# A change to a kernel

A Trainium2 kernel in Tile for eight cores. Each change is traced through the code before it is run; then its result is given, and at the end why.

## The inputs

From the reference program:

~~~python
kernel_name = 'mk_seq_preln_d1_jaxref_r8_515cb0'
~~~

The reference program's inputs, by name, type and shape, before any split over the cores:

~~~text
L0_attn_x: bfloat16 [8, 512, 256]
L0_attn_Wq: bfloat16 [256, 256]
L0_attn_bq: bfloat16 [256]
L0_attn_Wk: bfloat16 [64, 256]
L0_attn_bk: bfloat16 [64]
L0_attn_Wv: bfloat16 [64, 256]
L0_attn_bv: bfloat16 [64]
L0_attn_Wo: bfloat16 [256, 256]
L0_attn_bo: bfloat16 [256]
L0_ffn_gate_w: bfloat16 [64, 256]
L0_ffn_gu_w: bfloat16 [64, 128, 256]
L0_ffn_dp_w: bfloat16 [64, 256, 64]
L0_ffn_sh_gate_w: bfloat16 [64, 256]
L0_ffn_sh_up_w: bfloat16 [64, 256]
L0_ffn_sh_down_w: bfloat16 [256, 64]
L0_ffn_sh_gate1_w: bfloat16 [1, 256]
~~~

## The kernel

This version passes the check below.

~~~python
import contextlib
import numpy as np
import ml_dtypes
from concourse import mybir
import concourse.bass as bass
from concourse.libnrt import (
    PhysicalAddress,
    get_dma_mask_from_physical,
    logical_to_physical_core_id,
)
BF = mybir.dt.bfloat16
F32 = mybir.dt.float32
ACT = mybir.ActivationFunctionType
ALU = mybir.AluOpType
AX = mybir.AxisListType
ALL = ("core_a", "core_b", "hbm")
GROUPS = [list(range(8))]
T = 512
NEG = -1e30
HEADROOM = 75.0
L_MIN = 1e-29
def input_shard_spec():
    return {
        "L0_attn_x": (ALL, None, None),
        "L0_ffn_gu_w": (ALL, None, None),
        "L0_ffn_dp_w": (ALL, None, None),
    }
def _consts():
    ident = np.eye(128, dtype=np.float32)
    r = np.arange(128)
    perm = ((r[:, None] // 32 == r[None, :] // 32) & (r[:, None] % 16 == r[None, :] % 16)).astype(np.float32)
    src = np.concatenate([np.arange(16), np.arange(8, 16), np.arange(0, 8)])
    selq = np.zeros((128, 4, 2, 32), np.float32)
    selk = np.zeros((128, 4, 32), np.float32)
    for a in range(32):
        for j in range(4):
            selk[16 * j + src[a], j, a] = 1.0
            for g in range(4):
                if j < 2:
                    selq[64 * j + 16 * g + src[a], g, j, a] = 1.0
    fold = perm * (r[None, :] % 32 < 16)
    aug = (r[:, None] % 32 - 16 == np.arange(4)[None, :]).astype(np.float32)
    kone = -aug.sum(1, keepdims=True)
    first = (r[:, None] // 32 == r[None, :] // 32) & (r[:, None] % 32 < 16)
    seln = np.stack([first * aug[None, :, g] for g in range(4)], 1)
    mask_t = np.where(r[None, :] > r[:, None], NEG, 0.0)
    mats = np.concatenate([ident, selq.reshape(128, 256), selk.reshape(128, 128), aug, kone], 1)
    mats2 = np.concatenate([perm, fold, mask_t, mask_t.T, seln.reshape(128, 512), seln.sum(1) * 1.046875], 1)
    d = np.arange(8, dtype=np.float32)
    theta = (10000.0 ** (-2.0 * d / 16.0)).astype(np.float32)
    ang = np.arange(1, T + 1, dtype=np.float32)[None, :] * theta[:, None]
    cos = np.cos(ang)
    sin = np.sin(ang)
    cs = np.tile(np.concatenate([cos, cos, -sin, sin], 0), (4, 1))
    b = ml_dtypes.bfloat16
    return mats.astype(b), mats2.astype(b), cs.astype(b)
def kernel(tc, ins, outs):
    nc = tc.nc
    out = outs[0]
    mats_np, mats2_np, cs_np = _consts()
    mats_d = nc.inline_tensor(mats_np, name="kmats")
    mats2_d = nc.inline_tensor(mats2_np, name="kmats2")
    cs_d = nc.inline_tensor(cs_np, name="kcs")
    with contextlib.ExitStack() as es:
        pool = es.enter_context(tc.tile_pool(name="sb", bufs=1))
        work = es.enter_context(tc.tile_pool(name="wk", bufs=3))
        psum = es.enter_context(tc.tile_pool(name="ps", bufs=1, space=bass.MemoryType.PSUM))
        dram = es.enter_context(tc.tile_pool(name="dr", bufs=1, space=bass.MemoryType.DRAM))
        ET = mybir.EngineType
        def ps_tile(tag, shape, dt=F32):
            return psum.tile(shape, dt, tag=tag, name=tag, bufs={"gu": 3, "S": 3, "av": 1, "acc": 1}[tag])
        x = pool.tile([128, 4, 256], BF, name="x")
        xs = ins["L0_attn_x"].rearrange("o (c p) h -> p (o c) h", p=128)
        mats = pool.tile([128, 517], BF, name="mats")
        mats2 = pool.tile([128, 1152], BF, name="mats2")
        wq_n = pool.tile([128, 2, 256], BF, name="wq_n")
        wkv_n = pool.tile([64, 2, 256], BF, name="wkv_n")
        b_n = pool.tile([128, 3], BF, name="b_n")
        cs = pool.tile([128, T], BF, name="cs")
        gu_n = pool.tile([128, 8, 256], BF, name="gu_n")
        dp_n = pool.tile([128, 2, 8, 64], BF, name="dp_n")
        wo_n = pool.tile([128, 2, 256], BF, name="wo_n")
        gt_n = pool.tile([65, 256], BF, name="gt_n")
        sh_n = pool.tile([128, 256], BF, name="sh_n")
        sd_n = pool.tile([128, 2, 64], BF, name="sd_n")
        bvb = pool.tile([128, 64], BF, name="bvb")
        bob = pool.tile([128, 256], BF, name="bob")
        gus = ins["L0_ffn_gu_w"].rearrange("e i h -> i e h")
        nc.sync.dma_start(out=x[:], in_=xs)
        nc.scalar.dma_start(out=mats[:], in_=mats_d[:, :])
        nc.sync.dma_start(out=wq_n[:], in_=ins["L0_attn_Wq"].rearrange("(c p) h -> p c h", p=128))
        nc.scalar.dma_start(out=wkv_n[:, 0], in_=ins["L0_attn_Wk"][:, :])
        nc.scalar.dma_start(out=wkv_n[:, 1], in_=ins["L0_attn_Wv"][:, :])
        nc.sync.dma_start(out=gu_n[:, 0:4], in_=gus[:, 0:4])
        nc.scalar.dma_start(out=cs[:], in_=cs_d[:, :])
        nc.scalar.dma_start(out=mats2[:], in_=mats2_d[:, :])
        nc.sync.dma_start(out=gu_n[:, 4:8], in_=gus[:, 4:8])
        for ht in range(2):
            nc.sync.dma_start(
                out=dp_n[:, ht], in_=ins["L0_ffn_dp_w"][:, 128 * ht : 128 * ht + 128].rearrange("e p i -> p e i")
            )
        nc.gpsimd.dma_start(out=b_n[:, 0:2], in_=ins["L0_attn_bq"].rearrange("(c p) -> p c", p=128))
        nc.gpsimd.dma_start(out=b_n[0:64, 2:3], in_=ins["L0_attn_bk"][:].unsqueeze(1))
        nc.gpsimd.dma_start(out=bvb[:], in_=ins["L0_attn_bv"][:].partition_broadcast(128))
        nc.sync.dma_start(out=wo_n[:], in_=ins["L0_attn_Wo"].rearrange("(c p) h -> p c h", p=128))
        nc.sync.dma_start(out=bob[:], in_=ins["L0_attn_bo"][:].partition_broadcast(128))
        nc.sync.dma_start(out=gt_n[0:64], in_=ins["L0_ffn_gate_w"][:, :])
        nc.sync.dma_start(out=gt_n[64:65], in_=ins["L0_ffn_sh_gate1_w"][:, :])
        nc.sync.dma_start(out=sh_n[0:64], in_=ins["L0_ffn_sh_gate_w"][:, :])
        nc.sync.dma_start(out=sh_n[64:128], in_=ins["L0_ffn_sh_up_w"][:, :])
        nc.sync.dma_start(out=sd_n[:], in_=ins["L0_ffn_sh_down_w"].rearrange("(two p) i -> p two i", two=2))
        land = pool.tile([128, 8, 4, 256], BF, name="land")
        landf = land[:].rearrange("p a b c -> p (a b c)").bitcast(F32)
        nc.vector.memset(landf[:, 0:2400], 0.0)
        nc.gpsimd.memset(landf[:, 2400:4096], 0.0)
        mhalf = pool.tile([128, 1], F32, name="mhalf")
        nc.gpsimd.memset(mhalf[:], -0.5)
        va = pool.tile([128, 4, 4, 17], BF, name="va")
        nc.gpsimd.memset(va[:, :, :, 16:17], 1.0)
        ident = mats[:, 0:128]
        selq = mats[:, 128:384]
        selk = mats[0:64, 384:512]
        perm = mats2[:, 0:128]
        fold = mats2[:, 128:256]
        late_q = mats2[:, 256:384]
        late_k = mats2[:, 384:512]
        seln = mats2[:, 512:1024]
        selkn = mats2[:, 1024:1152]
        augc = pool.tile([128, 5], F32, name="augc")
        kone = augc[:, 4:5]
        mps = [pool.tile([128, 532], BF, name=f"mp{i}") for i in range(2)]
        for t in mps:
            nc.gpsimd.memset(t[:], 0.0)
        def transpose(dst_ps, src, k):
            nc.tensor.transpose(dst_ps, src, ident[0:k, 0:k])
        wg_m = [pool.tile([128, 1024], BF, name=f"wg_m{i}") for i in range(2)]
        wd_m = pool.tile([128, 1024], BF, name="wd_m")
        wg = [pool.tile([128, 8, 1024], BF, name=f"wg{i}") for i in range(2)]
        wd = pool.tile([128, 8, 1024], BF, name="wd")
        cc = es.enter_context(
            tc.collective(replica_groups=GROUPS, shared_outs=[wg[0][:], wg[1][:], wd[:], land[:]], sems=7)
        )
        def bcast(k, dst, src):
            inc = cc.remote_dma_broadcast_einops(dst[:], src[:], remote_sem=cc.sems[k], repeat="R p f -> S p R f")
            cc.wait_inc(cc.sems[k], inc, acquire=[dst[:]])
        def prep_gu(half):
            ps = ps_tile("gu", [128, 2, 2, 2, 2, 64], BF)
            for prl in range(2):
                for kt in range(2):
                    for e2 in range(2):
                        transpose(ps[:, prl, kt, :, e2, :], gu_n[:, 4 * half + 2 * prl + e2, kt * 128 : kt * 128 + 128], 128)
            pf = ps[:].rearrange("p a b c d e -> p (a b c d e)")
            nc.scalar.copy(wg_m[half][:, 0:512], pf[:, 0:512])
            nc.vector.tensor_copy(wg_m[half][:, 512:1024], pf[:, 512:1024])
            bcast(half, wg[half], wg_m[half])
        def prep_dp():
            ps = ps_tile("gu", [128, 4, 2, 128], BF)
            for pr in range(4):
                for tw in range(2):
                    transpose(ps[:, pr, tw], dp_n[:, tw, 2 * pr : 2 * pr + 2].rearrange("p a b -> p (a b)"), 128)
            pf = ps[:].rearrange("p a b c -> p (a b c)")
            nc.scalar.copy(wd_m[:, 0:512], pf[:, 0:512])
            nc.vector.tensor_copy(wd_m[:, 512:1024], pf[:, 512:1024])
            bcast(2, wd, wd_m)
        xb = pool.tile([128, 4, 256], F32, name="xb")
        xhT = pool.tile([128, 2, T], BF, name="xhT")
        xh1 = pool.tile([128, 4, 256], BF, name="xh1")
        mv1 = pool.tile([128, 4, 2], F32, name="mv1")
        rs1 = pool.tile([128, 4], F32, name="rs1")
        def ln1_stats(i0, i1):
            for i in range(i0, i1):
                st = work.tile([128, 6], F32, name="st")
                nc.vector.bn_stats(st[:], x[:, i])
                nc.vector.bn_aggr(mv1[:, i], st[:])
            n = i1 - i0
            ve = work.tile([128, 4], F32, name="ve1", bufs=2)
            nc.vector.tensor_scalar(ve[:, 0:n], mv1[:, i0:i1, 1], 1e-5, None, ALU.add)
            nc.gpsimd.tensor_tensor(rs1[:, i0:i1], ve[:, 0:n], mhalf[:].to_broadcast([128, n]), ALU.pow)
        def ln1(i):
            nc.vector.tensor_scalar(xh1[:, i], x[:, i], mv1[:, i, 0:1], rs1[:, i : i + 1], ALU.subtract, ALU.mult)
            ps = ps_tile("S", [128, 2, 128], BF)
            for kt in range(2):
                transpose(ps[:, kt], xh1[:, i, kt * 128 : (kt + 1) * 128], 128)
            nc.scalar.copy(xhT[:, :, i * 128 : (i + 1) * 128], ps[:])
        wqT = pool.tile([128, 2, 4, 128], BF, name="wqT")
        wkvT = pool.tile([128, 2, 192], BF, name="wkvT")
        bqk = pool.tile([128, 5], F32, name="bqk")
        def prep_qkv():
            nc.scalar.copy(augc[:], mats[:, 512:517])
            for kt in range(2):
                ps = ps_tile("S", [128, 4, 2, 64])
                for ot in range(2):
                    nc.tensor.matmul(
                        ps[:, :, ot], wq_n[:, ot, kt * 128 : kt * 128 + 128], selq, start=True, stop=True,
                        skip_group_check=True,
                    )
                wf = wqT[:, kt].rearrange("p a b -> p (a b)")
                pf = ps[:].rearrange("p a b c -> p (a b c)")
                if kt == 0:
                    nc.scalar.copy(wf, pf)
                else:
                    nc.vector.tensor_copy(wf, pf)
            ps = ps_tile("av", [128, 2, 192])
            for kt in range(2):
                sl = slice(kt * 128, kt * 128 + 128)
                nc.tensor.matmul(ps[:, kt, 0:128], wkv_n[:, 0, sl], selk, start=True, stop=True, skip_group_check=True)
                nc.tensor.matmul(
                    ps[:, kt, 128:192], wkv_n[:, 1, sl], ident[0:64, 0:64], start=True, stop=True, skip_group_check=True
                )
            nc.scalar.copy(wkvT[:], ps[:])
            ps = ps_tile("acc", [128, 5])
            for g in range(4):
                for ot in range(2):
                    nc.tensor.matmul(
                        ps[64 * ot : 64 * ot + 64, g : g + 1], selq[:, 64 * g : 64 * g + 64], b_n[:, ot : ot + 1],
                        start=True, stop=True, skip_group_check=True,
                    )
            nc.tensor.matmul(ps[:, 4:5], selk, b_n[0:64, 2:3], start=True, stop=True, skip_group_check=True)
            nc.vector.tensor_copy(bqk[:], ps[:])
        qT = pool.tile([128, 4, T], BF, name="qT")
        kT = pool.tile([128, T], BF, name="kT")
        kaug = pool.tile([128, T], BF, name="kaug")
        k32 = pool.tile([128, T], BF, name="k32")
        ksq = pool.tile([128, T], BF, name="ksq")
        qaug = pool.tile([128, 4, T], BF, name="qaug")
        def k_copies(t0, t1):
            sl = slice(t0, t1)
            ps = ps_tile("S", [128, t1 - t0])
            nc.tensor.matmul(ps[:], perm, k32[:, sl], start=True, stop=True)
            nc.scalar.copy(kT[:, sl], ps[:])
        def qkv(t0, t1, norms):
            n = t1 - t0
            sl = slice(t0, t1)
            ps = ps_tile("S", [128, n])
            for kt in range(2):
                nc.tensor.matmul(ps[:], wkvT[:, kt, 0:128], xhT[:, kt, sl], start=kt == 0, stop=kt == 1)
            nc.vector.scalar_tensor_tensor(k32[:, sl], ps[:], bqk[:, 4:5], cs[:, sl], ALU.add, ALU.mult)
            nc.scalar.activation(ksq[:, sl], ps[:], ACT.Square, bias=bqk[:, 4:5])
            yield
            sq = work.tile([128, 4, 384], BF, name="sq", bufs=1) if norms else None
            for g in range(4):
                pq = ps_tile("gu", [128, n])
                for kt in range(2):
                    nc.tensor.matmul(pq[:], wqT[:, kt, g], xhT[:, kt, sl], start=kt == 0, stop=kt == 1)
                nc.vector.scalar_tensor_tensor(qT[:, g, sl], pq[:], bqk[:, g : g + 1], cs[:, sl], ALU.add, ALU.mult)
                if norms:
                    nc.scalar.activation(sq[:, g, 0:n], pq[:], ACT.Square, bias=bqk[:, g : g + 1])
                if g == 0:
                    if not norms:
                        k_copies(t0, t1)
                    ps = ps_tile("S", [128, n])
                    nc.tensor.matmul(ps[:], fold, k32[:, sl], start=True, stop=True)
                    nc.scalar.activation(kaug[:, sl], ps[:], ACT.Identity, bias=kone)
                yield
            for i in range(t0 // 128, t1 // 128):
                pv = ps_tile("S", [128, 64])
                for kt in range(2):
                    nc.tensor.matmul(
                        pv[:], xhT[:, kt, i * 128 : (i + 1) * 128], wkvT[:, kt, 128:192], start=kt == 0, stop=kt == 1
                    )
                nc.vector.tensor_tensor(
                    va[:, i, :, 0:16],
                    pv[:].rearrange("p (j d) -> p j d", j=4),
                    bvb[:].rearrange("p (j d) -> p j d", j=4),
                    ALU.add,
                )
            yield
            if not norms:
                return
            nk = ps_tile("S", [128, 4, 128])
            nc.tensor.matmul(nk[:].rearrange("p a b -> p (a b)"), selkn, ksq[:], start=True, stop=True)
            km = work.tile([128, 4], F32, name="km", bufs=1)
            nc.vector.tensor_reduce(km[:], nk[:], AX.X, ALU.max)
            for i in range(1, 4):
                nc.vector.tensor_tensor(km[:, i : i + 1], km[:, i : i + 1], km[:, i - 1 : i], ALU.max)
            nq = ps_tile("S", [128, 3, 128])
            for g in range(4):
                nc.tensor.matmul(
                    nq[:].rearrange("p a b -> p (a b)"), seln[:, 128 * g : 128 * g + 128], sq[:, g], start=g == 0,
                    stop=g == 3,
                )
            b2 = work.tile([128, 3, 128], F32, name="b2", bufs=1)
            nc.vector.tensor_tensor(b2[:], nq[:], km[:, 1:4].unsqueeze(2).to_broadcast([128, 3, 128]), ALU.mult)
            c = [(s_ / 2 - 4 * HEADROOM, 0.5 / s_) for s_ in (400.0, 800.0, 1600.0)]
            u1 = work.tile([128, 3, 128], F32, name="u1", bufs=1)
            u2 = work.tile([128, 3, 128], F32, name="u2", bufs=1)
            nc.vector.tensor_scalar(u1[:], b2[:], c[0][1], c[0][0] - c[1][0], ALU.mult, ALU.add)
            nc.vector.scalar_tensor_tensor(u2[:], b2[:], c[1][1], u1[:], ALU.mult, ALU.min)
            yield
            nc.vector.tensor_scalar(u1[:], u2[:], c[1][0] - c[2][0], None, ALU.add)
            nc.vector.scalar_tensor_tensor(u2[:], b2[:], c[2][1], u1[:], ALU.mult, ALU.min)
            sh = work.tile([128, 3, 128], BF, name="sh", bufs=1)
            nc.vector.tensor_scalar(sh[:], u2[:], c[2][0], 0.0, ALU.add, ALU.max)
            yield
            for g in range(4):
                pf = ps_tile("S", [128, n])
                nc.tensor.matmul(pf[:], fold, qT[:, g, sl], start=True, stop=True)
                nc.vector.scalar_tensor_tensor(
                    qaug[:, g, sl], sh[:].rearrange("p a b -> p (a b)"), augc[:, g : g + 1], pf[:], ALU.mult, ALU.add
                )
                yield
        wsm = pool.tile([128, 2, 450], BF, name="wsm")
        sdT = pool.tile([64, 256], BF, name="sdT")
        def prep_small():
            ps = ps_tile("acc", [128, 2, 450], BF)
            for kt in range(2):
                sl = slice(kt * 128, (kt + 1) * 128)
                for ot in range(2):
                    transpose(ps[:, kt, ot * 128 : (ot + 1) * 128], wo_n[:, ot, sl], 128)
                transpose(ps[:, kt, 256:384], sh_n[:, sl], 128)
                transpose(ps[:, kt, 384:449], gt_n[:, sl], 65)
            nc.scalar.copy(wsm[:, :, 0:449], ps[:, :, 0:449])
            ps = ps_tile("S", [64, 2, 128], BF)
            for tw in range(2):
                transpose(ps[:, tw], sd_n[:, tw], 128)
            nc.vector.tensor_copy(sdT[:], ps[:].rearrange("p a b -> p (a b)"))
        woT = wsm[:, :, 0:256]
        shT = wsm[:, :, 256:384]
        gtT = wsm[:, :, 384:449]
        def true_max(i):
            q_sl = slice(i * 128, (i + 1) * 128)
            L = (i + 1) * 128
            nh = (4, 2, 1, 1)[i]
            mx = work.tile([128, 16], F32, name="mx", bufs=2)
            order = [(g, j) for g in range(0, 4, nh) for j in range(4)]
            for b0 in range(0, len(order), 3):
                batch = [(g, j, ps_tile("S", [128, nh, L])) for g, j in order[b0 : b0 + 3]]
                for h in range(nh):
                    for g, j, S in batch:
                        rows = slice(32 * j, 32 * j + 32)
                        nc.tensor.matmul(
                            S[:, h], qT[rows, g + h, q_sl], kT[rows, 0:L], start=h == 0, stop=False,
                            skip_group_check=True,
                        )
                for g, j, S in batch:
                    nc.tensor.matmul(
                        S[:, :, i * 128 : L], late_k, ident.unsqueeze(1).to_broadcast([128, nh, 128]),
                        start=False, stop=True, skip_group_check=True,
                    )
                    nc.vector.tensor_reduce(mx[:, 4 * j + g : 4 * j + g + nh], S[:], AX.X, ALU.max)
                yield
            mp = mps[i % 2]
            nc.vector.tensor_scalar(
                mp[:, 16:532].rearrange("p (g r) -> p g r", r=129)[:, :, 0:128:32],
                mx[:].rearrange("p (j g) -> p g j", g=4), 1.0, None, ALU.mult,
            )
            pm = ps_tile("S", [128, 4, 128])
            nc.tensor.matmul(pm[:], fold, qT[:, :, q_sl], start=True, stop=False, skip_group_check=True)
            for g in range(4):
                nc.tensor.matmul(
                    pm[:, g], mp[:, g * 128 : (g + 1) * 128], ident, start=False, stop=g == 3, skip_group_check=True
                )
            nc.scalar.copy(qaug[:, :, q_sl], pm[:])
            yield
        yall = pool.tile([128, 4, 16, 16], BF, name="yall")
        lall = pool.tile([128, 4, 16], F32, name="lall")
        def attention(i):
            q_sl = slice(i * 128, (i + 1) * 128)
            av = ps_tile("av", [128, 16, 17])
            def weigh(kt, j, P):
                for g in range(4):
                    nc.tensor.matmul(
                        av[:, 4 * j + g], P[:, g], va[:, kt, j],
                        start=(kt == i and j == 0 and g == 0), stop=(kt == 0), skip_group_check=True,
                    )
            prev = []
            units = [(kt, j) for kt in range(i, -1, -1) for j in range(4)]
            for b0 in range(0, len(units), 3):
                batch = [(kt, j, ps_tile("S", [128, 4, 128])) for kt, j in units[b0 : b0 + 3]]
                PT = work.tile([128, 3, 4, 128], BF, name="PT", bufs=4)
                for kt, j, S in batch:
                    rows = slice(32 * j, 32 * j + 32)
                    nc.tensor.matmul(
                        S[:], kaug[rows, kt * 128 : (kt + 1) * 128], qaug[rows, :, q_sl], start=True, stop=kt != i,
                        skip_group_check=True,
                    )
                for u, (kt, j, S) in enumerate(batch):
                    if kt == i:
                        nc.tensor.matmul(
                            S[:], late_q, ident.unsqueeze(1).to_broadcast([128, 4, 128]),
                            start=False, stop=True, skip_group_check=True,
                        )
                    nc.scalar.activation(PT[:, u], S[:], ACT.Exp, scale=0.25)
                for p in prev:
                    weigh(*p)
                prev = [(kt, j, PT[:, u]) for u, (kt, j, S) in enumerate(batch)]
                yield
            for p in prev:
                weigh(*p)
            nc.vector.tensor_scalar(lall[:, i], av[:, :, 16], 1e-30, None, ALU.max)
            rl = work.tile([128, 16], F32, name="rl")
            nc.vector.reciprocal(rl[:], lall[:, i])
            nc.vector.tensor_tensor(
                yall[:, i], av[:, :, 0:16], rl[:].unsqueeze(2).to_broadcast([128, 16, 16]), ALU.mult
            )
            yield
        x1 = pool.tile([128, 4, 256], F32, name="x1")
        x2T = pool.tile([128, 2, T], BF, name="x2T")
        wTd = dram.tile([4, 66, 128], BF, name="wTd")
        wb = [
            (pool.tile([128, 32, 128], BF, name=f"wb{k}"), pool.tile([64, 128], BF, name=f"wbs{k}")) for k in range(3)
        ]
        def post(i, wscale):
            pt = ps_tile("S", [128, 2, 128], BF)
            yf = yall[:, i].rearrange("p a b -> p (a b)")
            for c in range(2):
                transpose(pt[:, c], yf[:, c * 128 : (c + 1) * 128], 128)
            yT = work.tile([128, 2, 128], BF, name="yT")
            nc.scalar.copy(yT[:], pt[:])
            yield
            po = ps_tile("S", [128, 256])
            for c in range(2):
                nc.tensor.matmul(po[:], yT[:, c], woT[:, c], start=c == 0, stop=c == 1)
            nc.vector.tensor_tensor(x1[:, i], po[:], xb[:, i], ALU.add)
            xh = work.tile([128, 256], BF, name="xh")
            st = work.tile([128, 6], F32, name="st")
            nc.vector.bn_stats(st[:], x1[:, i])
            mv = work.tile([128, 2], F32, name="mv")
            nc.vector.bn_aggr(mv[:], st[:])
            ve = work.tile([128, 1], F32, name="ve")
            nc.vector.tensor_scalar(ve[:], mv[:, 1:2], 1e-5, None, ALU.add)
            rs = work.tile([128, 1], F32, name="rs")
            nc.gpsimd.tensor_tensor(rs[:], ve[:], mhalf[:], ALU.pow)
            yield
            nc.vector.tensor_scalar(xh[:], x1[:, i], mv[:, 0:1], rs[:], ALU.subtract, ALU.mult)
            yield
            pt = ps_tile("S", [128, 2, 128], BF)
            for c in range(2):
                transpose(pt[:, c], xh[:, c * 128 : (c + 1) * 128], 128)
            nc.scalar.copy(x2T[:, :, i * 128 : (i + 1) * 128], pt[:])
            yield
            pl = ps_tile("S", [128, 65])
            for c in range(2):
                nc.tensor.matmul(pl[:], x2T[:, c, i * 128 : (i + 1) * 128], gtT[:, c], start=c == 0, stop=c == 1)
            lg = work.tile([128, 65], F32, name="lg")
            nc.vector.tensor_copy(lg[:], pl[:])
            yield
            m8 = work.tile([128, 8], F32, name="m8")
            nc.vector.max(m8[:], lg[:, 0:64])
            nb = work.tile([128, 1], F32, name="nb1")
            nc.vector.tensor_scalar(nb[:], m8[:, 0:1], -1.0, None, ALU.mult)
            ex = work.tile([128, 64], F32, name="ex")
            nc.scalar.activation(ex[:], lg[:, 0:64], ACT.Exp, bias=nb[:], scale=1.0)
            sg = work.tile([128, 1], F32, name="sg")
            nc.scalar.activation(sg[:], lg[:, 64:65], ACT.Exp, scale=-1.0)
            yield
            mr = work.tile([128, 64], F32, name="mr")
            nc.vector.match_replace(mr[:], m8[:], lg[:, 0:64], 3e38)
            sel = work.tile([128, 64], F32, name="sel")
            sm = work.tile([128, 2], F32, name="sm")
            nc.vector.scalar_tensor_tensor(sel[:], mr[:], 3e38, ex[:], ALU.is_ge, ALU.mult, accum_out=sm[:, 0:1])
            nc.vector.tensor_scalar(sm[:, 1:2], sg[:], 1.0, None, ALU.add)
            rsm = work.tile([128, 2], F32, name="rsm")
            nc.vector.reciprocal(rsm[:], sm[:])
            w = work.tile([128, 65], BF, name="w")
            nc.vector.tensor_scalar(
                w[:, 0:64].rearrange("p (e2 pr) -> p pr e2", e2=2),
                sel[:].rearrange("p (pr e2) -> p pr e2", e2=2),
                rsm[:, 0:1], wscale, ALU.mult, ALU.mult,
            )
            nc.vector.tensor_scalar(w[:, 64:65], rsm[:, 1:2], wscale, None, ALU.mult)
            yield
            pw = ps_tile("S", [65, 128], BF)
            nc.tensor.transpose(pw[:], w[:], ident)
            wT = work.tile([65, 128], BF, name="wT")
            nc.scalar.copy(wT[:], pw[:])
            nc.sync.dma_start(out=wTd[i, 0:65], in_=wT[:])
            wbi, wbs = wb[i % 3]
            for e2 in range(2):
                nc.sync.dma_start(
                    out=wbi[64 * e2 : 64 * e2 + 64].rearrange("p a b -> p (a b)"),
                    in_=wTd[i, 32 * e2 : 32 * e2 + 32].rearrange("a b -> (a b)").partition_broadcast(64),
                )
            nc.sync.dma_start(out=wbs[:], in_=wTd[i, 64].partition_broadcast(64))
        res = pool.tile([128, 4, 256], BF, name="res")
        def experts(i, tanh, wlag=0):
            sl = slice(i * 128, (i + 1) * 128)
            wbi, wbs = wb[i % 3]
            acc = ps_tile("acc", [128, 256])
            groups = [(8, 0)] + [(rp, h) for h in range(2) for rp in range(4)]
            pend = []
            unweighted = []
            def weight(gi, t3, dst, src, wt):
                eng = nc.gpsimd if tanh else nc.vector
                eng.tensor_tensor(dst, src, wt, ALU.mult)
                pend.append((gi, t3))
            def down(gi, t3):
                rp, h = groups[gi]
                P, n = (64, 1) if rp == 8 else (128, 4)
                for q in range(n):
                    if rp == 8:
                        rw = sdT[:]
                    else:
                        r, pr = 2 * rp + q // 2, 2 * h + q % 2
                        rw = wd[:, r, 256 * pr : 256 * pr + 256]
                    nc.tensor.matmul(
                        acc[:], t3[0:P, q], rw, start=(gi == 0 and q == 0), stop=(gi == 8 and q == n - 1),
                        skip_group_check=True,
                    )
            for gi, (rp, h) in enumerate(groups):
                shared = rp == 8
                P, n = (64, 1) if shared else (128, 4)
                bank = []
                for ty in range(2):
                    ps = ps_tile("gu", [128, 4, 128])
                    bank.append(ps)
                    for q in range(n):
                        for kt in range(2):
                            if shared:
                                lw = shT[:, kt, ty * 64 : ty * 64 + 64]
                            else:
                                r, prl = 2 * rp + q // 2, q % 2
                                o = ((prl * 2 + kt) * 2 + ty) * 128
                                lw = wg[h][:, r, o : o + 128]
                            nc.tensor.matmul(
                                ps[0:P, q], lw, x2T[:, kt, sl], start=kt == 0, stop=kt == 1, skip_group_check=True
                            )
                gp, up = bank[0][0:P, 0:n], bank[1][0:P, 0:n]
                if shared:
                    wt = wbs[:].unsqueeze(1)
                    view = lambda t: t[0:P, 0:n]
                else:
                    wt = wbi[:].rearrange("p (r h q) t -> p r h q t", r=8, h=2)[:, 2 * rp : 2 * rp + 2, h]
                    view = lambda t: t[:].rearrange("p (a b) t -> p a b t", a=2)
                t2 = work.tile([128, 4, 128], BF, name="t2", bufs=7)
                t3 = work.tile([128, 4, 128], BF, name="t3", bufs=6)
                s = work.tile([128, 4, 128], BF, name="s", bufs=4)
                if tanh:
                    th = work.tile([128, 4, 128], BF, name="th", bufs=3)
                    nc.scalar.activation(th[0:P, 0:n], gp, ACT.Tanh, scale=0.5)
                    nc.vector.scalar_tensor_tensor(s[0:P, 0:n], th[0:P, 0:n], 1.0, gp, ALU.add, ALU.mult)
                    if True:
                        u = work.tile([128, 4, 128], BF, name="u", bufs=3)
                        nc.scalar.copy(u[0:P, 0:n], up)
                        nc.vector.tensor_tensor(t2[0:P, 0:n], s[0:P, 0:n], u[0:P, 0:n], ALU.mult)
                else:
                    nc.scalar.activation(s[0:P, 0:n], gp, ACT.Silu)
                    nc.vector.tensor_tensor(t2[0:P, 0:n], s[0:P, 0:n], up, ALU.mult)
                unweighted.append((gi, t3, view(t3), view(t2), wt))
                if len(unweighted) > wlag:
                    weight(*unweighted.pop(0))
                if len(pend) > 2:
                    down(*pend.pop(0))
                yield
            while unweighted or pend:
                if unweighted:
                    weight(*unweighted.pop(0))
                if len(pend) > 2 or not unweighted:
                    down(*pend.pop(0))
            nc.vector.tensor_tensor(res[:, i], acc[:], x1[:, i], ALU.add)
        ov = out.rearrange("b (c p) h -> p b c h", p=128)
        def send(i):
            recv = cc.sems[3 + i]
            for arm in tc.SwitchCoreId([mybir.EngineType.Pool], n=128):
                lg = arm.logical
                base, me = lg - lg % 8, lg % 8
                root = logical_to_physical_core_id(base, arm.node_id_4, trn_type="TRN2")
                pa = PhysicalAddress.from_phys(root, node_id=arm.node_id_4)
                if me != 0:
                    cc.remote_dma(
                        land[:, me, i], res[:, i], remote_sem=recv, pid=pa.pnc, routing_id=pa.rid,
                        dma_engine_mask=get_dma_mask_from_physical(arm.pa.phys, root),
                    )
                else:
                    tot = 0
                    for r in range(1, 8):
                        ph = logical_to_physical_core_id(base + r, arm.node_id_4, trn_type="TRN2")
                        tot += bin(get_dma_mask_from_physical(ph, root)).count("1")
                    cc.wait_inc(recv, tot, acquire=[land[:, :, i]])
            nc.sync.dma_start(out=ov[:, 0, i], in_=res[:, i])
            nc.sync.dma_start(out=ov[:, 1:8, i], in_=land[:, 1:8, i])
        def run(*gens):
            for _ in mix(*gens):
                pass
        def seq(*gens):
            for g in gens:
                for _ in g:
                    yield
        def mix(main, other=(), per=1.0):
            other = iter(other)
            due = 0.0
            for _ in main:
                due += per
                while due >= 1.0:
                    due -= 1.0
                    next(other, None)
                yield
        def drain(g):
            for _ in g:
                pass
        def step(g, n):
            for _ in range(n):
                next(g, None)
        def seq(*gens):
            for g in gens:
                for _ in g:
                    yield
        def mix(main, other, per):
            due = 0.0
            for _ in main:
                due += per
                while due >= 1.0:
                    due -= 1.0
                    next(other, None)
                yield
        def each(*fns):
            for f in fns:
                r = f()
                if r is not None:
                    yield from r
                else:
                    yield
        def add_bo():
            for i in range(4):
                nc.gpsimd.tensor_tensor(xb[:, i], x[:, i], bob[:], ALU.add)
        def check():
            lm = work.tile([128, 1], F32, name="lm", bufs=1)
            nc.vector.tensor_reduce(lm[:], lall[:, 1:4], AX.XY, ALU.min)
            bad = work.tile([128, 1], BF, name="bad", bufs=1)
            nc.vector.tensor_scalar(bad[:], lm[:], L_MIN, None, ALU.is_lt)
            yield
            pb = ps_tile("S", [1, 128], BF)
            nc.tensor.transpose(pb[:], bad[:], ident)
            nc.vector.tensor_reduce(flag[:], pb[:], AX.X, ALU.max)
            yield
        flag = pool.tile([1, 1], mybir.dt.int32, name="flag")
        ln1_stats(0, 1)
        ln1(0)
        prep_qkv()
        ln1_stats(1, 4)
        drain(qkv(0, 128, False))
        fill = each(
            lambda: prep_gu(0), lambda: prep_gu(1), prep_small, add_bo, lambda: prep_dp(), lambda: ln1(1),
            lambda: ln1(2), lambda: ln1(3), lambda: qkv(128, 512, True),
        )
        drain(seq(true_max(0), attention(0)))
        step(fill, 5)
        drain(post(0, 0.5))
        e0, e1, e2, e3 = (experts(i, i < 2, 0) for i in range(4))
        drain(fill)
        drain(attention(1))
        drain(post(1, 0.5))
        r2 = seq(attention(2), post(2, 1.0), attention(3), check())
        drain(mix(e0, r2, 1))
        drain(mix(e1, r2, 2))
        drain(r2)
        with tc.If(nc.values_load(flag[0:1, 0:1], min_val=0, max_val=1) > 0):
            k_copies(128, 512)
            for i in range(1, 4):
                drain(true_max(i))
                drain(attention(i))
                if i < 3:
                    drain(post(i, 0.5 * i))
            drain(experts(1, True))
        drain(mix(e2, post(3, 1.0), 2))
        step(e3, 2)
        send(0)
        send(1)
        step(e3, 2)
        send(2)
        drain(e3)
        send(3)
~~~

## The check

Each version is built for the chip and then run in the instruction-level simulator with its race detector on. The run must end, and the outputs must be finite and agree with the reference within bounds. A version can fail by a data race, a semaphore race, a deadlock, NaN or inf, wrong values, a read of memory that it has not written, or a refusal by the build. The simulator fills memory that was never written with NaN and refuses most reads of bytes that still belong to an earlier tile. Tile gives a tile its slot at its first write; tiles of one tag take their slots in the order in which the code first writes them, while other ready work may be reordered; a deadlock over slots is found when the kernel is built.

## Change 1, to the kernel above

~~~diff
--- before.py
+++ after.py
@@ -67,7 +67,10 @@
         psum = es.enter_context(tc.tile_pool(name="ps", bufs=1, space=bass.MemoryType.PSUM))
         dram = es.enter_context(tc.tile_pool(name="dr", bufs=1, space=bass.MemoryType.DRAM))
         ET = mybir.EngineType
+        redo = []
         def ps_tile(tag, shape, dt=F32):
+            if redo:
+                tag = {"gu": "S", "acc": "av"}.get(tag, tag)
             return psum.tile(shape, dt, tag=tag, name=tag, bufs={"gu": 3, "S": 3, "av": 1, "acc": 1}[tag])
         x = pool.tile([128, 4, 256], BF, name="x")
         xs = ins["L0_attn_x"].rearrange("o (c p) h -> p (o c) h", p=128)
@@ -178,7 +181,7 @@
             nc.gpsimd.tensor_tensor(rs1[:, i0:i1], ve[:, 0:n], mhalf[:].to_broadcast([128, n]), ALU.pow)
         def ln1(i):
             nc.vector.tensor_scalar(xh1[:, i], x[:, i], mv1[:, i, 0:1], rs1[:, i : i + 1], ALU.subtract, ALU.mult)
-            ps = ps_tile("S", [128, 2, 128], BF)
+            ps = ps_tile("gu", [128, 2, 128], BF)
             for kt in range(2):
                 transpose(ps[:, kt], xh1[:, i, kt * 128 : (kt + 1) * 128], 128)
             nc.scalar.copy(xhT[:, :, i * 128 : (i + 1) * 128], ps[:])
@@ -188,7 +191,7 @@
         def prep_qkv():
             nc.scalar.copy(augc[:], mats[:, 512:517])
             for kt in range(2):
-                ps = ps_tile("S", [128, 4, 2, 64])
+                ps = ps_tile("gu", [128, 4, 2, 64])
                 for ot in range(2):
                     nc.tensor.matmul(
                         ps[:, :, ot], wq_n[:, ot, kt * 128 : kt * 128 + 128], selq, start=True, stop=True,
@@ -200,7 +203,7 @@
                     nc.scalar.copy(wf, pf)
                 else:
                     nc.vector.tensor_copy(wf, pf)
-            ps = ps_tile("av", [128, 2, 192])
+            ps = ps_tile("gu", [128, 2, 192])
             for kt in range(2):
                 sl = slice(kt * 128, kt * 128 + 128)
                 nc.tensor.matmul(ps[:, kt, 0:128], wkv_n[:, 0, sl], selk, start=True, stop=True, skip_group_check=True)
@@ -208,7 +211,7 @@
                     ps[:, kt, 128:192], wkv_n[:, 1, sl], ident[0:64, 0:64], start=True, stop=True, skip_group_check=True
                 )
             nc.scalar.copy(wkvT[:], ps[:])
-            ps = ps_tile("acc", [128, 5])
+            ps = ps_tile("gu", [128, 5])
             for g in range(4):
                 for ot in range(2):
                     nc.tensor.matmul(
@@ -225,13 +228,13 @@
         qaug = pool.tile([128, 4, T], BF, name="qaug")
         def k_copies(t0, t1):
             sl = slice(t0, t1)
-            ps = ps_tile("S", [128, t1 - t0])
+            ps = ps_tile("gu", [128, t1 - t0])
             nc.tensor.matmul(ps[:], perm, k32[:, sl], start=True, stop=True)
             nc.scalar.copy(kT[:, sl], ps[:])
         def qkv(t0, t1, norms):
             n = t1 - t0
             sl = slice(t0, t1)
-            ps = ps_tile("S", [128, n])
+            ps = ps_tile("gu", [128, n])
             for kt in range(2):
                 nc.tensor.matmul(ps[:], wkvT[:, kt, 0:128], xhT[:, kt, sl], start=kt == 0, stop=kt == 1)
             nc.vector.scalar_tensor_tensor(k32[:, sl], ps[:], bqk[:, 4:5], cs[:, sl], ALU.add, ALU.mult)
@@ -248,12 +251,12 @@
                 if g == 0:
                     if not norms:
                         k_copies(t0, t1)
-                    ps = ps_tile("S", [128, n])
+                    ps = ps_tile("gu", [128, n])
                     nc.tensor.matmul(ps[:], fold, k32[:, sl], start=True, stop=True)
                     nc.scalar.activation(kaug[:, sl], ps[:], ACT.Identity, bias=kone)
                 yield
             for i in range(t0 // 128, t1 // 128):
-                pv = ps_tile("S", [128, 64])
+                pv = ps_tile("gu", [128, 64])
                 for kt in range(2):
                     nc.tensor.matmul(
                         pv[:], xhT[:, kt, i * 128 : (i + 1) * 128], wkvT[:, kt, 128:192], start=kt == 0, stop=kt == 1
@@ -267,13 +270,13 @@
             yield
             if not norms:
                 return
-            nk = ps_tile("S", [128, 4, 128])
+            nk = ps_tile("gu", [128, 4, 128])
             nc.tensor.matmul(nk[:].rearrange("p a b -> p (a b)"), selkn, ksq[:], start=True, stop=True)
             km = work.tile([128, 4], F32, name="km", bufs=1)
             nc.vector.tensor_reduce(km[:], nk[:], AX.X, ALU.max)
             for i in range(1, 4):
                 nc.vector.tensor_tensor(km[:, i : i + 1], km[:, i : i + 1], km[:, i - 1 : i], ALU.max)
-            nq = ps_tile("S", [128, 3, 128])
+            nq = ps_tile("gu", [128, 3, 128])
             for g in range(4):
                 nc.tensor.matmul(
                     nq[:].rearrange("p a b -> p (a b)"), seln[:, 128 * g : 128 * g + 128], sq[:, g], start=g == 0,
@@ -293,7 +296,7 @@
             nc.vector.tensor_scalar(sh[:], u2[:], c[2][0], 0.0, ALU.add, ALU.max)
             yield
             for g in range(4):
-                pf = ps_tile("S", [128, n])
+                pf = ps_tile("gu", [128, n])
                 nc.tensor.matmul(pf[:], fold, qT[:, g, sl], start=True, stop=True)
                 nc.vector.scalar_tensor_tensor(
                     qaug[:, g, sl], sh[:].rearrange("p a b -> p (a b)"), augc[:, g : g + 1], pf[:], ALU.mult, ALU.add
@@ -302,7 +305,7 @@
         wsm = pool.tile([128, 2, 450], BF, name="wsm")
         sdT = pool.tile([64, 256], BF, name="sdT")
         def prep_small():
-            ps = ps_tile("acc", [128, 2, 450], BF)
+            ps = ps_tile("gu", [128, 2, 450], BF)
             for kt in range(2):
                 sl = slice(kt * 128, (kt + 1) * 128)
                 for ot in range(2):
@@ -310,7 +313,7 @@
                 transpose(ps[:, kt, 256:384], sh_n[:, sl], 128)
                 transpose(ps[:, kt, 384:449], gt_n[:, sl], 65)
             nc.scalar.copy(wsm[:, :, 0:449], ps[:, :, 0:449])
-            ps = ps_tile("S", [64, 2, 128], BF)
+            ps = ps_tile("gu", [64, 2, 128], BF)
             for tw in range(2):
                 transpose(ps[:, tw], sd_n[:, tw], 128)
             nc.vector.tensor_copy(sdT[:], ps[:].rearrange("p a b -> p (a b)"))
@@ -367,7 +370,7 @@
             units = [(kt, j) for kt in range(i, -1, -1) for j in range(4)]
             for b0 in range(0, len(units), 3):
                 batch = [(kt, j, ps_tile("S", [128, 4, 128])) for kt, j in units[b0 : b0 + 3]]
-                PT = work.tile([128, 3, 4, 128], BF, name="PT", bufs=4)
+                PT = work.tile([128, 3, 4, 128], BF, name="PT", bufs=3)
                 for kt, j, S in batch:
                     rows = slice(32 * j, 32 * j + 32)
                     nc.tensor.matmul(
@@ -473,11 +476,17 @@
                 )
             nc.sync.dma_start(out=wbs[:], in_=wTd[i, 64].partition_broadcast(64))
         res = pool.tile([128, 4, 256], BF, name="res")
-        def experts(i, tanh, wlag=0):
+        def xp_tile(name, bufs):
+            if redo:
+                name, bufs = name + "_redo", {"t3": 4, "t2": 2}.get(name, 1)
+            return work.tile([128, 4, 128], BF, name=name, bufs=bufs)
+        def experts(i, tanh, wlag=0, part=None):
             sl = slice(i * 128, (i + 1) * 128)
             wbi, wbs = wb[i % 3]
             acc = ps_tile("acc", [128, 256])
             groups = [(8, 0)] + [(rp, h) for h in range(2) for rp in range(4)]
+            if part is not None:
+                groups = groups[:5] if part == 0 else groups[5:]
             pend = []
             unweighted = []
             def weight(gi, t3, dst, src, wt):
@@ -494,7 +503,7 @@
                         r, pr = 2 * rp + q // 2, 2 * h + q % 2
                         rw = wd[:, r, 256 * pr : 256 * pr + 256]
                     nc.tensor.matmul(
-                        acc[:], t3[0:P, q], rw, start=(gi == 0 and q == 0), stop=(gi == 8 and q == n - 1),
+                        acc[:], t3[0:P, q], rw, start=(gi == 0 and q == 0), stop=(gi == len(groups) - 1 and q == n - 1),
                         skip_group_check=True,
                     )
             for gi, (rp, h) in enumerate(groups):
@@ -522,15 +531,15 @@
                 else:
                     wt = wbi[:].rearrange("p (r h q) t -> p r h q t", r=8, h=2)[:, 2 * rp : 2 * rp + 2, h]
                     view = lambda t: t[:].rearrange("p (a b) t -> p a b t", a=2)
-                t2 = work.tile([128, 4, 128], BF, name="t2", bufs=7)
-                t3 = work.tile([128, 4, 128], BF, name="t3", bufs=6)
-                s = work.tile([128, 4, 128], BF, name="s", bufs=4)
+                t2 = xp_tile("t2", 5)
+                t3 = xp_tile("t3", 6)
+                s = xp_tile("s", 4)
                 if tanh:
-                    th = work.tile([128, 4, 128], BF, name="th", bufs=3)
+                    th = xp_tile("th", 3)
                     nc.scalar.activation(th[0:P, 0:n], gp, ACT.Tanh, scale=0.5)
                     nc.vector.scalar_tensor_tensor(s[0:P, 0:n], th[0:P, 0:n], 1.0, gp, ALU.add, ALU.mult)
                     if True:
-                        u = work.tile([128, 4, 128], BF, name="u", bufs=3)
+                        u = xp_tile("u", 3)
                         nc.scalar.copy(u[0:P, 0:n], up)
                         nc.vector.tensor_tensor(t2[0:P, 0:n], s[0:P, 0:n], u[0:P, 0:n], ALU.mult)
                 else:
@@ -547,7 +556,7 @@
                     weight(*unweighted.pop(0))
                 if len(pend) > 2 or not unweighted:
                     down(*pend.pop(0))
-            nc.vector.tensor_tensor(res[:, i], acc[:], x1[:, i], ALU.add)
+            nc.vector.tensor_tensor(x1[:, i] if part == 0 else res[:, i], acc[:], x1[:, i], ALU.add)
         ov = out.rearrange("b (c p) h -> p b c h", p=128)
         def send(i):
             recv = cc.sems[3 + i]
@@ -634,25 +643,28 @@
             lambda: ln1(2), lambda: ln1(3), lambda: qkv(128, 512, True),
         )
         drain(seq(true_max(0), attention(0)))
-        step(fill, 5)
         drain(post(0, 0.5))
-        e0, e1, e2, e3 = (experts(i, i < 2, 0) for i in range(4))
+        e0a, e0b = (experts(0, True, part=k) for k in range(2))
+        e1, e2, e3 = (experts(i, i < 2) for i in range(1, 4))
         drain(fill)
         drain(attention(1))
         drain(post(1, 0.5))
-        r2 = seq(attention(2), post(2, 1.0), attention(3), check())
-        drain(mix(e0, r2, 1))
-        drain(mix(e1, r2, 2))
+        r2 = seq(attention(2), post(2, 1.0), attention(3), check(), post(3, 1.0))
+        drain(e0a)
+        drain(mix(e1, r2, 3))
         drain(r2)
+        step(e0b, 2)
         with tc.If(nc.values_load(flag[0:1, 0:1], min_val=0, max_val=1) > 0):
             k_copies(128, 512)
             for i in range(1, 4):
                 drain(true_max(i))
                 drain(attention(i))
-                if i < 3:
-                    drain(post(i, 0.5 * i))
+                drain(post(i, 0.5 if i < 2 else 1.0))
+            redo.append(1)
             drain(experts(1, True))
-        drain(mix(e2, post(3, 1.0), 2))
+            redo.clear()
+        drain(e0b)
+        drain(e2)
         step(e3, 2)
         send(0)
         send(1)
~~~

### Trace

1. Hunks in the diff's order.
   - `ps_tile`: a list `redo`; while it is non-empty, tag "gu" becomes "S" and "acc" becomes "av".
   - `ln1`, `prep_qkv`, `k_copies`, `qkv`, `prep_small`: PSUM tiles move from "S", "av" and "acc" to "gu" (3 banks).
   - `attention`: PT goes from 4 buffers to 3.
   - `xp_tile`: the normal names, or `*_redo` names with 4, 2, 1, 1 and 1 buffers; t2 goes from 7 to 5.
   - `experts`: a `part` argument cuts the 9 groups into 5 and 4; `stop` uses `len(groups) - 1`; part 0 writes `x1[:, i]`.
   - Driver: `step(fill, 5)` is removed; e0 becomes e0a and e0b; `post(3, 1.0)` joins r2; `step(e0b, 2)` comes before the If; the If body runs post for i = 3 too and sets `redo` around `experts(1, True)`; e0b and e2 are drained after it.

2. PSUM tags. The banks are still gu 3 + S 3 + av 1 + acc 1 = 8, each tile at most 2 KiB. `prep_small`'s [128, 2, 450] BF tile is 1800 bytes, and `qkv`'s [128, 4, 128] F32 tile is 2048. In `qkv`, g = 0 holds `pq` until its two readers have run, then takes a gu tile in `k_copies` and one for `fold`. Each is written and read before the code goes further, and none waits on a later gu tile, so three slots rotate without a cycle.

3. acc. e0a writes acc and ends with `nc.vector.tensor_tensor(x1[:, i] ...)`, which releases it. e1 takes it next. `step(e0b, 2)` calls `ps_tile("acc", ...)` but reaches only pend lengths 1 and 2, and `down` needs `len(pend) > 2`. So e0b has not written its acc before the If, and holds no slot. Inside the If, `experts(1, True)` uses av, which `attention(3)` has released by then. No cycle over banks appears.

4. Slots inside the redo. The two t3 tiles of e0b stay live across the If under the name t3, while the redo uses t3_redo with 4 slots. pend reaches 3 before `down` frees one, so at most 3 or 4 are live. The two S tiles of a redo group fit in 3 slots. PT with 3 buffers has to hold `prev` and the current batch, which is 2. These counts hold.

5. SBUF space. Per partition, padded to 32 bytes, the change is +9216 (4 + 2 + 1 + 1 + 1 redo tiles of 1024 bytes) − 2048 (t2) − 3072 (PT) = +4096.
   - Pool: land 16384, wg 32768, wd 16384, wb 3 × 8448 = 25344, which is 90880. Loaded inputs and constants from x to bob: 17600. mhalf, va, augc and mps: 2784. wg_m and wd_m: 6144. xb, xhT, xh1, mv1, rs1: 8256. wqT, wkvT, bqk: 2848. qT, kT, kaug, k32, ksq, qaug: 12288. wsm, sdT: 2336. yall, lall, x1, x2T: 8448. res, flag: 2080. Sum 153664.
   - Work: the small attention, norm and post tiles including PT (9216) come to 26432; t2 5120, t3 6144, s 4096, th 3072, u 3072; lm and bad 64; redo 9216. Sum 57216.
   - Total 210880 bytes. The Trainium skill (the SBUF page) gives about 208 KiB usable, 212992 bytes. About 2 KiB is left, so the space fits.

6. The two-part accumulation. `groups[:5]` is the shared group and the four h = 0 groups; `groups[5:]` is the four h = 1 groups. Each part starts with gi = 0, q = 0 and stops at its own last group, so `start` and `stop` match. e0a puts acc + x1 into `x1[:, 0]` in place with equal access patterns, and e0b adds its acc to that. The sum would be right if its weights were. The last readers of the old `x1[:, 0]`, in `post(0)`, come earlier in program order.

7. The removed `step(fill, 5)`. What did it run? `fill = each(lambda: prep_gu(0), lambda: prep_gu(1), prep_small, add_bo, lambda: prep_dp(), ...)`. `each` is a generator and runs nothing until stepped. The first four functions return None and yield once each, and so does `prep_dp`. So five steps ran both `prep_gu` calls, `prep_small`, `add_bo` and `prep_dp` before `post(0, 0.5)`. The code after the change is:
   - `drain(seq(true_max(0), attention(0)))`
   - `drain(post(0, 0.5))`
   - the e0a/e0b and e1/e2/e3 generators are created
   - `drain(fill)`

8. Does `post(0)` need any of it? After the yT copy it issues `nc.tensor.matmul(po[:], yT[:, c], woT[:, c], ...)`, with `woT = wsm[:, :, 0:256]`. The only writer of wsm is `nc.scalar.copy(wsm[:, :, 0:449], ps[:, :, 0:449])` in `prep_small`. Next comes `nc.vector.tensor_tensor(x1[:, i], po[:], xb[:, i], ALU.add)`; the only writer of xb is `add_bo`. Later `gtT = wsm[:, :, 384:449]` is read for the logits. Is there an earlier writer? The memsets cover land, mhalf, va and mps only, and no DMA targets wsm or xb. `prep_small` and `add_bo` are called nowhere but in `fill`, whose first step is now `drain(fill)`.

9. Could Tile's reordering rescue it? Dependencies follow the order in which the code issues accesses. The later write of wsm is a write after the read, so it has to wait for the read. The first matmul of `post(0)` therefore reads wsm before any instruction has written it, on every schedule; wsm has not even had the first write that gives it a slot. The NaN that would follow into x1 is a consequence of that read.

10. wb[0]. `post(3)` writes `wb[3 % 3]`, which is wb[0], and r2 is drained before `step(e0b, 2)`. e0b reads `wbi` from wb[0] for token block 0, so the h = 1 groups get block 3's weights, at scale 1.0 instead of 0.5. Tile orders these accesses, so there is no race; the values are finite and wrong. This fault is separate and is met later.

11. The If body. `k_copies(128, 512)` reads k32, which is written by then. `post(3)` recomputes wb[0] and `experts(1, True)` reads wb[1]. Nothing unwritten is read there, and the remote sends and their semaphores are unchanged.

12. Weighing. Step 8 is certain and comes first: `post(0)` reads wsm and xb, which nothing has written at that point in the program. Step 10 would give wrong values further on. The forecast is a failure on a read of unwritten memory, reported either when the tile is read without a slot or when the simulator reaches the matmul on `woT`.

Verdict before the run: it reads memory that it has not written, or goes out of bounds (chance of passing: 2 in 100).

### Result

The version read memory that it had not written, or went out of bounds.

~~~text
concourse.bass_interp.WorkerFailure: Worker process crashed during simulation: 1 (exit code 1), 2 (exit code 1), 3 (exit code 1), 4 (exit code 1), 5 (exit code 1), 6 (exit code 1), 7 (exit code 1), 8 (exit code 1)
Worker 1 raised RuntimeError: Attempt to read data for sbuf tensor wsm_176 (id: 47) accessed memory that's uninitialized
(The other workers' errors are in this exception's `raised`, and on stderr.)
~~~

## Trying a fix

Steps 7 and 8 found it: tensor wsm_176 (id: 47) is wsm, which post(0) reads through woT before prep_small. Restore step(fill, 5). Step 10's wb[0] clobber also needs mending: block 3 can take wb[1], written once the experts of block 1, redo included, have read it.

~~~diff
--- before.py
+++ after.py
@@ -469,5 +469,5 @@
             nc.scalar.copy(wT[:], pw[:])
             nc.sync.dma_start(out=wTd[i, 0:65], in_=wT[:])
-            wbi, wbs = wb[i % 3]
+            wbi, wbs = wb[(0, 1, 2, 1)[i]]
             for e2 in range(2):
                 nc.sync.dma_start(
@@ -483,5 +483,5 @@
         def experts(i, tanh, wlag=0, part=None):
             sl = slice(i * 128, (i + 1) * 128)
-            wbi, wbs = wb[i % 3]
+            wbi, wbs = wb[(0, 1, 2, 1)[i]]
             acc = ps_tile("acc", [128, 256])
             groups = [(8, 0)] + [(rp, h) for h in range(2) for rp in range(4)]
@@ -644,4 +644,5 @@
         )
         drain(seq(true_max(0), attention(0)))
+        step(fill, 5)
         drain(post(0, 0.5))
         e0a, e0b = (experts(0, True, part=k) for k in range(2))
@@ -660,8 +661,10 @@
                 drain(true_max(i))
                 drain(attention(i))
-                drain(post(i, 0.5 if i < 2 else 1.0))
+                if i < 3:
+                    drain(post(i, 0.5 * i))
             redo.append(1)
             drain(experts(1, True))
             redo.clear()
+            drain(post(3, 1.0))
         drain(e0b)
         drain(e2)
~~~

The five steps write wsm and xb before post(0). r2 has 28 yields and e1 drives 27 of its steps, so post(3) writes wb[1] after e1's last read; in the If it follows experts(1, True). wb[0] survives for e0b and no buffer is added. The risks left are the tight SBUF total of step 5 and tiles of e0b held across the If; both look sound. Chance of passing: 83 in 100.

The patched version passed the check.

The pass confirms that the restored `step(fill, 5)` removes the unwritten read and that the whole patch builds and agrees with the reference; it was not run on a chip. It cures the fault. Block 3's DMAs into `wb[1]` now wait for `e1`'s reads. The `wb` hunks were not tested alone, and the result does not show whether the If body ran. Calling `post(3, 1.0)` only after `drain(e0b)`, and neither in `r2` nor in the If, would also spare `wb[0]`.

## Why change 1 failed

The deciding rule is Tile's: dependencies follow the order in which the code issues accesses, so a write traced after a read cannot supply it. Before the change, the same `step(fill, 5)` put `prep_small` and `add_bo` ahead of `post(0, 0.5)` and protected both `woT` and `xb`. A chip would be harmed: block 0's projection would use whatever bytes the SBUF held, since no line fills `wsm` earlier. Not run.

The trace in hindsight. The forecast was right. Steps 7 and 8 decided it, and both hold.

One detail of step 2 is false: it merges two paths of `qkv`. With `norms` false `pq` has one reader and `k_copies` runs; with `norms` true it has two readers and `k_copies` does not run. The conclusion that three slots rotate without a cycle stands. The space sum recounts to 153664 + 57216 = 210880 bytes against about 208 KiB, and the net growth to 4096.

The failing run settles step 12's open choice: the program was built, and the simulator refused the read. That also bears out the space and slot counts of steps 2 to 5 as far as the build goes. The patched version keeps those buffer counts and passes.

The overwrite of `wb[0]` in step 10 was never reached, so its wrong values were not run. The printed order of `r2` and `e0b` supports it, and the patched version removes it in the same try as the first fault.

To carry over. When a driver line that steps a generator is removed or moved, list the calls those steps ran and find, for each tile they write, the first reader now traced ahead of them. When a tile ring such as `wb[i % 3]` is refilled earlier, check that every pending part has already read the old contents.
